# A change to a kernel

A Trainium2 kernel in Tile. Each change is traced through the code before it is run; then its result is given, and at the end why.

## The inputs

The reference program's inputs, by name, type and shape:

~~~text
x: float32 [8, 256, 256]
ctx_2048: float32 [8, 256, 512]
itok_Bx1_68_817: int32 [8, 1]
mask_BxS2_fk1: float32 [8, 256]
mask_BxS2_ik0: int32 [8, 256]
mask_BxS2_if0: int32 [8, 256]
L0_attn_wq_w: float32 [256, 256]
L0_attn_wk_w: float32 [256, 256]
L0_attn_wv_w: float32 [256, 256]
L0_attn_q_norm_w: float32 [256]
L0_attn_k_norm_w: float32 [256]
L0_attn_alpha_w: float32 [1, 16384]
L0_attn_theta_w: float32 [1, 16384]
L0_attn_eta_w: float32 [1, 16384]
L0_attn_mem_w0: float32 [512, 256]
L0_attn_mem_w1: float32 [256, 512]
L0_attn_mem_ln_w: float32 [256]
L0_xattn_W_src: float32 [512, 512]
L0_xattn_b_src: float32 [512]
L0_xattn_W_tgt: float32 [256, 256]
L0_xattn_b_tgt: float32 [256]
L0_xattn_W_out: float32 [256, 512]
L0_xattn_b_out: float32 [256]
L0_ffn_Wg: float32 [8, 256, 256]
L0_ffn_Wu: float32 [8, 256, 256]
L0_ffn_Wd: float32 [8, 256, 256]
L0_ffn_Wr: float32 [256, 8]
L0_ffn_temperature: float32 [1]
L1_attn_W_toP: float32 [256, 128]
L1_attn_W_U: float32 [256, 128, 4]
L1_attn_W_F: float32 [256, 128]
L1_attn_W_V: float32 [128, 4]
L1_attn_W_lam: float32 [128, 64]
L1_attn_B_mat: float32 [128, 64]
L1_attn_C_mat: float32 [64, 128]
L1_attn_W_fromP: float32 [128, 256]
L1_xattn_b: float32 [256]
L1_ffn_router_w: float32 [32, 256]
L1_ffn_router_bias: float32 [32]
L1_ffn_gate_w: float32 [32, 128, 256]
L1_ffn_up_w: float32 [32, 128, 256]
L1_ffn_down_w: float32 [32, 256, 128]
L1_ffn_sgate_w: float32 [512, 256]
L1_ffn_sup_w: float32 [512, 256]
L1_ffn_sdown_w: float32 [256, 512]
L2_attn_Wq: float32 [256, 256]
L2_attn_Wk: float32 [256, 256]
L2_attn_Wv: float32 [256, 256]
L2_attn_Wo: float32 [256, 256]
L2_attn_ln_w: float32 [256]
L2_attn_ln_b: float32 [256]
L2_xattn_b: float32 [1]
L2_ffn_w_gate: int32 [768, 256]
L2_ffn_w_up: int32 [768, 256]
L2_ffn_w_down: int32 [256, 768]
L3_attn_Wq: float32 [256, 256]
L3_attn_bq: float32 [256]
L3_attn_Wk: float32 [256, 256]
L3_attn_bk: float32 [256]
L3_attn_Wv: float32 [256, 256]
L3_attn_bv: float32 [256]
L3_attn_Wo: float32 [256, 256]
L3_attn_bo: float32 [256]
L3_attn_Wq_lsr: float32 [16, 16, 32]
L3_attn_Wk_lsr: float32 [16, 16, 32]
L3_xattn_W_in: float32 [256, 256]
L3_xattn_b_in: float32 [256]
L3_xattn_g_res: float32 [256]
L3_xattn_g_init: float32 [512]
L3_ffn_w1: float32 [256, 1024]
L3_ffn_b1: float32 [1024]
L3_ffn_w2: float32 [1024, 256]
L3_ffn_b2: float32 [256]
~~~

## The kernel

This version passes the check below. Parts that the changes do not touch are left out, as marked.

~~~python
import math
from contextlib import ExitStack
import numpy as np
import concourse.bass as bass
import concourse.tile as tile
from concourse import mybir
from concourse._compat import with_exitstack
from concourse.masks import make_identity
F32 = mybir.dt.float32
I32 = mybir.dt.int32
BF16 = mybir.dt.bfloat16
FP16 = mybir.dt.float16
# ... lines 13 to 17 left out
P = 128
B, S, D = 8, 256, 256
N = B * S
NT = N // P
# ... lines 22 to 31 left out
def k_of(ap, k):
    return ap.rearrange("p (k n) -> p k n", k=k)
# ... lines 34 to 47 left out
class Decoder:
    def __init__(self, ctx, tc, dram, out):
        self.tc, self.nc, self.dram, self.out = tc, tc.nc, dram, out
        nc = self.nc
        pool = lambda name, bufs, **kw: ctx.enter_context(tc.tile_pool(name=name, bufs=bufs, **kw))
        self.const = pool("const", 1)
        self.res = pool("res", 1)
        self.ring = pool("ring", RING)
        self.small = pool("small", 3)
# ... lines 57 to 63 stand in the diff
            nc.sync.dma_start(xb, dram["x"][b].rearrange("(h p) d -> p h d", p=P))
            self.x.append(xb)
        self.xn = self.res.tile([P, NT, D], F32, tag="xn", name="xn")
        self.xnT = self.res.tile([P, 2, N], F32, tag="xnT", name="xnT")
# ... lines 68 to 75 stand in the diff
        self.tri = self.const.tile([P, 3, P], BF16, tag="tri", name="tri")
        nc.gpsimd.tensor_copy(self.tri[:, 0, :], self.ident)
        nc.gpsimd.tensor_copy(self.tri[:, 1:3, :].rearrange("p a s -> p (a s)"), self.cst[:, C_CAUSAL : C_CAUSAL + S])
    def filled(self, name, shape, value):
        t = self.const.tile(shape, F32, tag=name, name=name)
        self.nc.vector.memset(t, value)
        return t
    def weights(self, src, dtype=F32):
        n = src.shape[1]
# ... lines 85 to 89 left out
    def row(self, name, pool, dtype=F32):
        shape = [P, self.dram[name].shape[1]]
        t = pool.tile(shape, dtype, tag=f"row_{name}", name=f"row_{name}", bufs=1)
        self.nc.scalar.dma_start(t, self.dram[name].to_broadcast(shape))
        return t
    def plain(self, name, pool):
        src = self.dram[name]
        t = pool.tile(list(src.shape), F32, tag=f"in_{name}", name=f"in_{name}", bufs=1)
        self.nc.scalar.dma_start(t, src)
        return t
    def banks(self, tc, name):
        ctx = ExitStack()
        pool = lambda n, bufs: ctx.enter_context(
            tc.tile_pool(name=f"{name}_{n}", bufs=bufs, space=PSUM, reuse_waits="tile")
        )
        heads = name in ("l0_xattn", "l1_xattn", "l2_xattn", "l3_attn")
# ... lines 106 to 110 left out
    def turned(self, *shape):
        flat = self.ps_t.tile([P, 512], F32, tag="tp", name="tp")[:, : math.prod(shape)]
        axes = " ".join("abc"[: len(shape)])
        sizes = dict(zip("abc", shape))
        return flat.rearrange(f"p ({axes}) -> p {axes}", **sizes)
    def bank(self, *shape):
        return self.ps_m.tile([P, *shape], F32, tag="mm", name="mm")
    def mm(self, out, *pairs):
        for i, (lhsT, rhs) in enumerate(pairs):
            self.pe(self.nc.tensor.matmul(out, lhsT=lhsT, rhs=rhs, start=i == 0, stop=i == len(pairs) - 1))
    def pe(self, ins):
# ... lines 122 to 128 stand in the diff
        if self.flip and self.pinned != "both":
            self.nc.vector.tensor_copy(dst, src)
        else:
            self.nc.scalar.copy(dst, src)
    def transposed(self, dst, srcs):
        for g in range(0, len(srcs), 4):
            part = srcs[g : g + 4]
            ps = self.ps_t.tile([P, 512], F32, tag="tp", name="tp")
# ... lines 137 to 178 stand in the diff
    def wides(self, pool, name, bufs, dh, ones=()):
        R = 32 if dh == 16 else 64
        out = []
        for i in range(bufs):
            t = pool.tile([P, 2, 512 // R, R], F32, tag=f"{name}{i}", name=f"{name}{i}", bufs=1)
            self.nc.gpsimd.memset(t, 0.0)
            for c in ones:
                self.nc.gpsimd.memset(t[:, :, :, c], 1.0)
            out.append(t)
        return out
    def groups(self, *parts):
        ps = self.turned(len(parts), S)
        for i, (dst, wide, g) in enumerate(parts):
# ... lines 192 to 196 left out
        for i, (dst, wide, g) in enumerate(parts):
            self.nc.scalar.copy(dst, ps[:, i, :])
    def attend(self, pool, nh, dh, prepare, finish, scale=1.0, causal=False):
        nc = self.nc
        R = 32 if dh == 16 else 64
        hp = P // R
        halves = hp == 4
# ... lines 204 to 207 left out
        at = lambda slot, fn: todo.setdefault(slot, []).append(fn)
        state, banks, ps, live_p, sums = {}, {}, {}, {}, {}
# ... lines 210 to 213 left out
        def masked(bank, cols, which):
            out = bank.rearrange("p (x s) -> p x s", s=P)[:, 0 : cols // P + 1 : cols // P, :]
            mask = self.tri[:, which : which + 1, :].to_broadcast([P, 2, P])
# ... lines 217 to 282 left out
        def divide(G):
# ... lines 284 to 290 left out
            for t in range(2):
                self.pe(nc.tensor.transpose(flat[:, t, :], oT[:, t * P : (t + 1) * P], self.ident))
            rden = self.small.tile([P, 2, hp], F32, tag="rden", name="rden")
            self.dve(nc.vector.reciprocal(rden, pt[:, :, :, dh]))
            self.dve(nc.vector.tensor_tensor(
                o[:, :, g * hp * dh : (g + 1) * hp * dh].rearrange("p t (h d) -> p t h d", d=dh),
                pt[:, :, :, :dh], rden.unsqueeze(3).to_broadcast([P, 2, hp, dh]), ALU.mult,
# ... lines 298 to 305 stand in the diff
                if 0 <= G < total // hp:
                    if i == 0:
                        qTs[G] = pool.tile([P, S], F32, tag="qT", name="qT", bufs=8)
                    parts.append((qTs[G], state[G * hp // nh][0], G % 4))
            if parts:
                self.groups(*parts)
        def ready(b, value):
            state[b] = value
        for b in range(B):
            for before, fn in prepare(b):
                at(b * nh - before, lambda b=b, fn=fn: ready(b, fn()))
        count = total // hp
        for G in range(-6, count + 6):
            def together(G=G):
                turn(G + 2, G - 1)
                if 0 <= G - 4 < count:
                    divide(G - 4)
                if 0 <= G - 3 < count:
# ... lines 324 to 330 stand in the diff
            m = n - lag
            if halves:
# ... lines 333 to 337 left out
            for fn in todo.pop(n, ()):
                fn()
            now[0] += 1
        self.pinned = False
# ... lines 342 to 346 left out
    def top_k(self, pool, s, e, k):
# ... lines 348 to 362 left out
        nc.vector.tensor_tensor(count, count, room.unsqueeze(2).to_broadcast([P, NT, e]), ALU.is_le)
# ... lines 364 to 366 left out
    def normalise(self, pool, w, least):
        nc = self.nc
        e = w.shape[2]
        total = pool.tile([P, NT], F32, tag="total", name="total")
        nc.vector.tensor_reduce(total, w, axis=AX.X, op=ALU.add)
# ... lines 372 to 381 stand in the diff
            if i == 0:
                accs[blk] = self.ps_a.tile([P, 4, D], F32, tag="acc", name="acc")
            acc = accs[blk]
            for t in range(4):
                self.pe(nc.tensor.matmul(
                    acc[:, t, :], lhsT=hT[:, t * P : (t + 1) * P], rhs=units[i][2],
                    start=i == 0 and t % 2 == 0, stop=i == len(units) - 1 and t % 2 == 1,
                ))
            if i < len(units) - 1:
                return
            if weight is None:
                for j in range(2):
                    self.add_to_x(2 * blk + j, None, acc[:, 2 * j : 2 * j + 2, :])
            else:
                for j in range(4):
# ... lines 397 to 403 stand in the diff
                self.mm(g, *[(gate[:, k, :], self.xnT[:, k, cols]) for k in range(2)])
                self.mm(u, *[(up[:, k, :], self.xnT[:, k, cols]) for k in range(2)])
                hT = pool.tile([P, 512], F32, tag="hT", name="hT", bufs=2)
                nc.scalar.activation(hT, g, AF.Silu)
                nc.vector.tensor_tensor(hT, hT, u, ALU.mult)
                if last:
                    narrow(*last)
                last = blk, i, hT
                yield
        narrow(*last)
        yield
    def l0_attn(self):
# ... lines 416 to 422 stand in the diff
            new = lambda tag, *shape: one.tile([P, *shape], F32, tag=tag, name=tag)
            twice = lambda tag, *shape: two.tile([P, *shape], F32, tag=tag, name=tag)
            small = lambda tag, *shape: few.tile([P, *shape], F32, tag=tag, name=tag)
            w0T, w1T, w1 = new("w0T", 2, 512), new("w1T", 4, D), new("w1", 2, 512)
            nc.scalar.dma_start(w0T, k_of(dram["l0a_w0T"], 2))
            nc.scalar.dma_start(w1T, k_of(dram["l0a_w1T"], 4))
            nc.scalar.dma_start(w1, k_of(dram["l0a_w1"], 2))
            ln = self.row("l0a_ln", one)
            qnw, knw = self.row("l0a_qnw", one), self.row("l0a_knw", one)
            s0, s1, sl = new("s0", 2, 512), new("s1", 4, D), new("sl", D)
            root, minus = new("root", 1), new("minus", 4)
# ... lines 434 to 443 left out
            def bank(*shape):
                flat = self.bank(512)[:, : math.prod(shape)]
                return flat.rearrange("p (a b) -> p a b", b=shape[1]) if len(shape) > 1 else flat
# ... lines 447 to 454 left out
            for n in range(B + 1):
                if n < B:
                    stats, mv, rstd = small("stats", 2, 6), small("fmv", 2, 2), small("frs", 2)
# ... lines 458 to 462 left out
                if n > 0:
                    b = n - 1
                    mv, rstd = mvs.pop(b)
# ... lines 466 to 470 left out
                    tp = bank(4, P)
# ... lines 472 to 486 left out
            def keys(c):
# ... lines 488 to 509 left out
                for k in range(2):
                    tp = bank(4, P)
# ... lines 512 to 555 left out
            scalar.activation(ab, ab, AF.Sigmoid, scale=1.0 / B)
            vector.tensor_scalar(beta, ab[:, 0], -1.0, 1.0, op0=ALU.mult, op1=ALU.add)
            eta = ab[:, 1]
            def queries(ts):
                for t in ts:
# ... lines 561 to 567 stand in the diff
                        yield
                for u in ts[::4]:
                    ss, rs = small("ss", 4), small("rs", 4)
                    for i in range(4):
                        scalar.activation(self.junk[:, :D], self.xn[:, u + i, :], AF.Square, accum_out=ss[:, i : i + 1])
                    inverse_root(rs, ss, 1.0 / D, 1e-6)
# ... lines 574 to 578 left out
                    for k in range(2):
                        tp = bank(4, P)
# ... lines 581 to 587 left out
            def chunk(c):
                at = lambda a: a[:, c // 2, c % 2 : c % 2 + 1]
# ... lines 590 to 593 left out
                ss, r, a, m, mb = (small(n, 4) for n in ("css", "cr", "ca", "cm", "cb"))
# ... lines 595 to 599 left out
                dw0 = [self.ps_t.tile([P, 512], F32, tag="tp", name="tp") for _ in range(2)]
# ... lines 601 to 603 left out
                def turn(i):
                    tp = bank(4, P)
                    for j in range(4):
                        tensor.transpose(tp[:, j, :], h[:, i, j * P : (j + 1) * P], self.ident)
                    hT[i] = twice("hT", 4, P)
                    scalar.copy(hT[i], tp)
# ... lines 610 to 712 left out
                for k in range(2):
                    tp = bank(4, P)
# ... lines 715 to 720 left out
            for c in range(4):
                train = chunk(c)
                for n in range(10):
# ... lines 724 to 728 left out
                    if c in (1, 2) and 4 <= n < 7:
                        next(made[c + 1])
                    if c == 3 and 4 <= n:
                        next(asked[0], None)
                next(train)
                fill = made[c + 2] if c < 2 else asked[c - 2]
                next(fill)
                next(train)
# ... lines 737 to 745 stand in the diff
                if j == 0:
                    hTs[blk] = new(("sg", "h")[blk % 2], 4, 512)
                scalar.activation(hTs[blk][:, j, :], ps, AF.Silu)
            def answer(blk, i):
                ps = self.ps_t.tile([P, 512], F32, tag="tp", name="tp")[:, :D]
                product(ps, *[(hTs[blk][:, j, i * P : (i + 1) * P], w1T[:, j, :]) for j in range(4)])
                ss, r = small("ass", 1), small("ar", 1)
# ... lines 753 to 780 stand in the diff
        bsrc, btgt, bout = (self.row(f"l0x_b{n}", pool) for n in ("src", "tgt", "out"))
        mcol = self.plain("l0x_mask", pool)
        gone = pool.tile([P, NT], F32, tag="gone", name="gone", bufs=1)
        nc.vector.tensor_scalar(gone, mcol, 0.0, -BIG, op0=ALU.is_equal, op1=ALU.mult)
        qs = self.wides(pool, "q", 3, 32, [32])
        ks = self.wides(pool, "k", 2, 32, [33])
# ... lines 787 to 799 stand in the diff
                kv = self.bank(512)
                cT = live["cT"]
                skv = pool.tile([P, 512], F32, tag="skv", name="skv")
                sq = pool.tile([P, D], F32, tag="sq", name="sq")
# ... lines 804 to 815 stand in the diff
                self.groups(*[(live["kT"][:, i, :], k, i) for i in (g, g + 1)])
                return q, live["kT"], v
            return [
                (11, load), (9, lambda: project(0)), (8, lambda: project(1)),
                (6, lambda: turn(0)), (4, lambda: turn(2)),
            ]
        def finish(b, o, later):
            xT = self.xnT[:, :, b * S : (b + 1) * S]
            oT = pool.tile([P, 2, S], F32, tag="oT", name="oT")
            def out():
                po = self.bank(2, D)
                for t in range(2):
                    ts = slice(t * P, (t + 1) * P)
                    self.mm(
                        po[:, t, :], *[(xT[:, k, ts], wout[:, k, :]) for k in range(2)],
                        *[(oT[:, k, ts], wout[:, 2 + k, :]) for k in range(2)],
                    )
                self.add_to_x(b, None, po)
            later(2, lambda: self.features(oT, o))
            later(3, out)
            return 4
        self.attend(pool, 8, 32, prepare, finish, 1.0 / math.sqrt(32))
# ... lines 838 to 844 stand in the diff
        lg = self.bank(NT, E)
        for t in range(NT):
            self.mm(lg[:, t, :], *[(self.xnT[:, k, t * P : (t + 1) * P], wr[:, k, :]) for k in range(2)])
        new = lambda tag: pool.tile([P, NT, E], F32, tag=tag, name=tag, bufs=1)
# ... lines 849 to 857 left out
        nc.scalar.activation(w, dist, AF.Exp, scale=-1.0 / 0.1)
        nc.scalar.activation(fb, dist, AF.Exp, scale=-1.0 / 0.3)
# ... lines 860 to 867 left out
        nc.vector.tensor_tensor(fb, fb, w, ALU.subtract)
# ... lines 869 to 871 left out
        for e in range(E):
            t = self.weights(dram["l0f_w"][e])
            gate, up, down = (k_of(t[:, 512 * i : 512 * (i + 1)], 2) for i in range(3))
            units = []
# ... lines 876 to 885 stand in the diff
        w2 = self.weights(dram["l1a_w2"])
        wlam, bmat, cmat, wfrom = w2[:, :64], w2[:, 64:128], w2[:, 128:256], w2[:, 256:512]
        wv = self.row("l1a_wv", pool).rearrange("p (n a) -> p n a", a=4)
# ... lines 889 to 893 left out
        for blk in range(4):
# ... lines 895 to 911 left out
            for j in range(2):
                js, cols = slice(64 * j, 64 * j + 64), slice(j * S, (j + 1) * S)
                pc = self.bank(S)
                self.mm(pc, (cmat[js, :], st[js, :]))
                nc.vector.tensor_tensor(tT[:, cols], tT[:, cols], pc, ALU.add)
            for j in range(2):
                po = self.bank(2, D)
# ... lines 919 to 929 stand in the diff
            def start():
                kT = pool.tile([P, 4, S], F32, tag="kT", name="kT", bufs=3)
                nc.sync.dma_start(kT, k_of(dram[f"ctxK{dh}"], 4)[:, :, b * S : (b + 1) * S])
                for j in range(P // R):
                    at = R * j + dh
                    nc.sync.dma_start(kT[at : at + 1], mask[b : b + 1].unsqueeze(1).to_broadcast([1, 4, S]))
                v = pool.tile([P, 2, 256 // dh, R], F32, tag="v", name="v", bufs=3)
                nc.sync.dma_start(v, dram[f"ctxV{dh}"][b].rearrange("(t p) (h r) -> p t h r", p=P, r=R))
                for t in range(2):
                    xt = self.x[b][:, t, :].rearrange("p (h d) -> p h d", d=dh)
                    c = slice(2 * b + t, 2 * b + t + 1)
                    nc.gpsimd.tensor_scalar(
                        q[:, t, :, :dh], xt, mv[:, 2 * b + t, 0:1], rstd[:, c], op0=ALU.subtract, op1=ALU.mult
                    )
                return q, kT, v
            return [(14 if dh == 16 else 7, start)]
        def finish(b, o, later):
            nc.gpsimd.tensor_tensor(self.x[b], self.x[b], o, ALU.add)
            return 3
        self.attend(pool, 256 // dh, dh, prepare, finish)
    def l1_xattn(self, pool):
        nc, dram = self.nc, self.dram
        bias = pool.tile([B, S], F32, tag="bias", name="bias", bufs=1)
        nc.scalar.dma_start(bias, dram["l1x_b"].to_broadcast([B, S]))
# ... lines 954 to 957 left out
        mask = pool.tile([B, S], F32, tag="mask", name="mask", bufs=1)
        nc.vector.tensor_scalar(
# ... lines 960 to 966 stand in the diff
        tiles = N * K // P + E
        hbm, keep = self.hbm, self.between
        xd = hbm.tile([N, D], F32, tag="xd", name="xd")
        yd = hbm.tile([tiles * P, D], F32, tag="yd", name="yd")
        wall = pool.tile([P, E * 768], F32, tag="wall", name="wall", bufs=1)
        shared = [self.weights(dram["l1f_s"][i]) for i in range(2)]
        place = keep.tile([P, NT * K], I32, tag="place", name="place")
# ... lines 974 to 980 stand in the diff
            )
        for c in range(8):
            cols = slice(c * 3072, (c + 1) * 3072)
            tc.keep_in_program_order(nc.sync.dma_start(wall[:, cols], dram["l1f_w"][:, cols]))
        units = []
        for t in shared:
            for j in range(2):
                at = lambda n: t[:, 768 * j + 256 * n : 768 * j + 256 * (n + 1)]
                units.append((k_of(at(0), 2), k_of(at(1), 2), at(2)))
        work = self.expert_steps(pool, units)
        with tc.tile_pool(name="l1f_route", bufs=1, reuse_waits="tile") as route:
            self.pinned = True
            steps = self.route(route, place, token, who, w4)
# ... lines 994 to 1002 left out
        for _ in work:
            pass
        self.results = yd, place, w4
    def expert_results(self, pool, b):
        _, vector, _, gpsimd = self.in_order
        yd, place, w4 = self.results
        K = w4.shape[2]
# ... lines 1010 to 1020 left out
    def gather(self, dst, src, rows, engine=None):
# ... lines 1022 to 1024 left out
    def route(self, pool, place, token, who, w4):
        nc, dram = self.nc, self.dram
        E, K, T = 32, 4, token.shape[1]
# ... lines 1028 to 1062 left out
        at = new("at", NT, E)
        nc.vector.tensor_tensor(at, num.rearrange("p e t -> p t e"), rank, ALU.add)
        nc.vector.scalar_tensor_tensor(at, at, 1.0, top, op0=ALU.add, op1=ALU.mult)
# ... lines 1066 to 1074 left out
        iota = self.cst[:, C_IOTA : C_IOTA + S]
# ... lines 1076 to 1122 left out
        def turn(i):
            xg = pool.tile([P, D], F32, tag="xg", name="xg", bufs=6)
            self.gather(xg, xd, token[:, i : i + 1])
            ps = self.turned(2, P)
            for k in range(2):
                self.pe(nc.tensor.transpose(ps[:, k, :], xg[:, k * P : (k + 1) * P], self.ident))
            xT = pool.tile([P, 2, P], F32, tag="xT", name="xT")
            nc.vector.tensor_copy(xT, ps)
            live[i] = xT
# ... lines 1132 to 1158 left out
        self.pinned = True
# ... lines 1160 to 1163 left out
        self.pinned = False
# ... lines 1165 to 1168 left out
        vector.tensor_reduce(s, blocks, axis=AX.X, op=ALU.max, apply_absolute_value=True)
# ... lines 1170 to 1172 left out
    def e4m3(self, pool, vector, scalar, dst, src):
# ... lines 1174 to 1184 left out
        vector.tensor_tensor(y, y, m, ALU.subtract)
        yield
        for j in range(nb):
            scalar.activation(dst[:, j, :], y[:, j, :], AF.Identity, scale=s[:, j : j + 1])
        yield
    def l2_attn(self, pool):
        nc, dram = self.nc, self.dram
        lnw, lnb = self.row("l2a_lnw", pool), self.row("l2a_lnb", pool)
# ... lines 1193 to 1202 stand in the diff
        rnd = self.slot()
        blocks = lambda a, i: a.rearrange("p (n i) -> p n i", i=P)[:, 4 * i : 4 * i + 4]
        for i in range(4):
            yield from self.e4m3(pool, vector, scalar, blocks(rnd, i), blocks(raw, i))
        r4 = rnd.rearrange("p (w o i) -> p w o i", w=4, o=2)
        for k in range(2):
            for w in range(0, 4, 2):
                tp = self.ps_t.tile([P, 512], F32, tag="tp", name="tp")
# ... lines 1211 to 1214 left out
    def rounded_attention(self, pool, b, wk, lnw, lnb, root):
        tensor, vector, scalar, gpsimd = self.in_order
        small = lambda tag, *shape: self.small.tile([P, *shape], F32, tag=tag, name=tag)
        new = lambda tag, bufs, *shape: pool.tile([P, *shape], F32, tag=tag, name=tag, bufs=bufs)
        def moments(src):
            stats, mv = small("fst", 2, 6), small("fmv", 2, 2)
            for t in range(2):
                vector.bn_stats(stats[:, t, :], src[:, t, :])
                vector.bn_aggr(mv[:, t, :], stats[:, t, :])
            return mv
        def inverse_root(mv):
            rstd = small("frs", 2)
# ... lines 1227 to 1229 left out
        def turned(src):
            tp = self.ps_t.tile([P, 4, P], F32, tag="tp", name="tp")
            for i, block in enumerate(src):
                tensor.transpose(tp[:, i, :], block, self.ident)
            return tp
# ... lines 1235 to 1241 left out
        mv = moments(self.x[b])
        yield
        rstd = inverse_root(mv)
# ... lines 1245 to 1252 left out
        mv = moments(xb)
        yield
        rstd = inverse_root(mv)
# ... lines 1256 to 1261 left out
        tp = turned(of(xb))
# ... lines 1263 to 1268 left out
        pqk, pv, a, q8, scale = {}, {}, {}, {}, {}
# ... lines 1270 to 1304 left out
        tp = turned([a[0][:, i // 2, i % 2, :] for i in range(4)])
# ... lines 1306 to 1309 left out
        tp = turned([a[1][:, i // 2, i % 2, :] for i in range(4)])
# ... lines 1311 to 1313 left out
        ps = self.bank(2, S)
# ... lines 1315 to 1318 left out
        vector.tensor_reduce(nm, ps, axis=AX.X, op=ALU.max)
# ... lines 1320 to 1327 left out
        tp = turned(of(p))
# ... lines 1329 to 1343 left out
        tp = turned(of(o))
        yield
        oT = new("oT", 2, 2, S)
        scalar.copy(flat(oT), tp.rearrange("p i s -> p (i s)"))
        yield
        po = self.bank(2, D)
        for t in range(2):
# ... lines 1351 to 1356 stand in the diff
        nc.scalar.dma_start(bias, dram["l2x_b"].to_broadcast([B, 1]))
        mi = pool.tile([B, S], I32, tag="mi", name="mi", bufs=1)
        nc.scalar.dma_start(mi, dram["mask_i"])
# ... lines 1360 to 1369 stand in the diff
            w = raw.bitcast(F32)
            nc.vector.tensor_scalar_mul(w[:, :1536], raw[:, :1536], 1.0 / 127.0)
            parts.append(w[:, :1536])
        gate, up, down = k_of(parts[0], 2), k_of(parts[1], 2), k_of(parts[2], 6)
        units = []
# ... lines 1375 to 1384 stand in the diff
        wk = k_of(self.weights(dram["l3a_wk"])[:, :1024], 2)
        lsr = self.plain("l3a_lsr", pool)
        bq, bkw = self.plain("l3a_bq", pool), self.plain("l3a_bkw", pool)
        bv, bo = self.row("l3a_bv", pool), self.row("l3a_bo", pool)
        bqv = pool.tile([P, 512], F32, tag="bqv", name="bqv", bufs=1)
        nc.gpsimd.tensor_copy(bqv[:, D:], bv)
        nc.vector.tensor_tensor(
            bkw, bkw, self.cst[:, C_ONE17 : C_ONE17 + 1].to_broadcast([P, 4]), ALU.add
# ... lines 1393 to 1400 left out
        heads = self.cst[:, C_HEADS : C_HEADS + P].unsqueeze(1).to_broadcast([P, 2, P])
# ... lines 1402 to 1411 left out
        two = lambda r: r.unsqueeze(1).to_broadcast([P, 2, D])
# ... lines 1413 to 1442 left out
        def finish(b, o, later):
            oT = pool.tile([P, 2, S], F32, tag="oT", name="oT")
            def out():
                po = self.bank(2, D)
                for t in range(2):
                    self.mm(po[:, t, :], *[(oT[:, k, t * P : (t + 1) * P], wo[:, k, :]) for k in range(2)])
                self.add_to_x(b, None, po)
            later(2, lambda: self.features(oT, o))
            later(4, out)
            return 6
        self.attend(pool, 16, 16, prepare, finish, 1.0 / math.sqrt(32.0), causal=True)
    def l3_xattn(self, pool):
        nc, dram = self.nc, self.dram
# ... lines 1456 to 1489 stand in the diff
        nc.vector.tensor_tensor_scan(end, one[:B, :], lf, -1.0, op0=ALU.mult, op1=ALU.add)
        nc.vector.tensor_scalar(lf, end, 0.0, float(S), op0=ALU.is_lt, op1=ALU.mult)
        nc.vector.tensor_tensor(end, end, lf, ALU.add)
        idx = pool.tile([P, 2, B], F32, tag="idx", name="idx", bufs=1)
        pi = self.bank(2, B)
        for k in range(2):
            nc.tensor.transpose(pi[:, k, :], end[:, k * P : (k + 1) * P], self.ident[:B, :B])
        nc.vector.tensor_copy(idx, pi)
        iota = self.cst[:, C_IOTA : C_IOTA + S]
        decay = k_of(self.cst[:, C_DECAY : C_DECAY + 2 * S], 2)
        for b in range(B):
# ... lines 1501 to 1519 stand in the diff
            nc.vector.tensor_scalar(plug, plug, 0.0, float(S - 1), op0=ALU.max, op1=ALU.min)
            for k in range(2):
                nc.vector.tensor_scalar(
                    hit[:, k, :], plug, self.cst[:, C_PIDX + k : C_PIDX + k + 1], None, op0=ALU.is_equal
                )
            po = self.bank(2, D)
            for t in range(2):
                ts = slice(t * P, (t + 1) * P)
# ... lines 1528 to 1543 stand in the diff
                ps = self.bank(512)
                self.mm(ps, *[(w1[:, k, i * P : (i + 1) * P], self.xnT[:, k, bass.ts(blk, 512)]) for k in range(2)])
                nc.scalar.activation(hT[:, i, :], ps, AF.Relu, bias=b1[:, i : i + 1])
            for j in range(2):
                po = self.bank(2, D)
                for t in range(2):
# ... lines 1550 to 1556 stand in the diff
        for b in range(B):
# ... lines 1558 to 1564 stand in the diff
            with tc.tile_pool(name="l1f_hbm", bufs=1, space=bass.MemoryType.DRAM) as self.hbm:
                self.layers(self.l1_ffn, self.l2_attn)
        self.layers(self.l2_xattn, self.l2_ffn, self.l3_attn, self.l3_xattn, self.l3_ffn)
        self.store()
# ... lines 1569 to 1574 stand in the diff
                    layer(pool)
@with_exitstack
def decoder_kernel(ctx: ExitStack, tc: tile.TileContext, dram, out):
    Decoder(ctx, tc, dram, out).run()
# ... lines 1579 to 1600 left out
def laid_out(i):
    cat = lambda *parts: np.concatenate(parts, axis=1)
    T = lambda a: np.swapaxes(a, -1, -2)
    ctx = i["ctx_2048"]
    ctxT = ctx.reshape(N, 512).T
    kw, vw = {}, {}
    for dh, R in ((16, 32), (32, 64)):
# ... lines 1608 to 1625 left out
    both = lambda g, u: np.concatenate([T(g).reshape(-1, 2, P, g.shape[-2]), T(u).reshape(-1, 2, P, g.shape[-2])], axis=3)
# ... lines 1627 to 1703 left out
    dram = {
        k[3:]: nc.dram_tensor(k, a.shape, mybir.dt.from_np(a.dtype), kind="ExternalInput").ap()
        for k, a in arrays.items()
    }
# ... lines 1708 to 1712 left out
~~~

## The check

Each version is built for the chip and then run in the instruction-level simulator with its race detector on. The run must end, and the outputs must be finite and agree with the reference within bounds. A version can fail by a data race, a semaphore race, a deadlock, NaN or inf, wrong values, a read of memory that it has not written, or a refusal by the build. The simulator fills memory that was never written with NaN and refuses most reads of bytes that still belong to an earlier tile. Tile gives a tile its slot at its first write; tiles of one tag take their slots in the order in which the code first writes them, while other ready work may be reordered; a deadlock over slots is found when the kernel is built. The race detector takes semaphore waits and drains, with what follows from them, as order. Queue order serves between TensorE's matmuls and transposes, except in the row-tile case below; on another engine it does not order a compute instruction's write after an earlier compute instruction's read, whatever the distance. It also counts as data races, when nothing orders them, two engines on one PSUM bank and 32-partition quadrant, reads included; two matmuls from different row tiles of one tiling mode into one bank and quadrant; and two Pool instructions in which different Q7 cores both read or both write the same 16 partitions, the cores being counted from each operand's start partition. A wait on an engine's compute instruction covers its earlier compute instructions. Most reads of SBUF or PSUM bytes last written under another tensor's name are refused, padding included.

## Change 1, to the kernel above

~~~diff
--- before.py
+++ after.py
@@ -57,7 +57,7 @@
         self.in_order = [InOrder(tc, e) for e in (nc.tensor, nc.vector, nc.scalar, nc.gpsimd)]
         self.flip = 0
         self.side = "left"
-        self.pinned, self.measured = False, None
+        self.pinned, self.next, self.ready = False, None, None
         self.x = []
         for b in range(B):
             xb = self.res.tile([P, 2, D], F32, tag=f"x{b}", name=f"x{b}")
@@ -68,8 +68,8 @@
         self.ident = self.const.tile([P, P], F32, tag="ident", name="ident")
         make_identity(nc, self.ident)
         self.ones = self.filled("ones", [P, P], 1.0)
+        self.minus = self.filled("minus", [P, 2], -0.5)
         self.eps5 = self.filled("eps5", [P, 1], 1e-5)
-        self.eps6 = self.filled("eps6", [P, 1], 1e-6)
         self.junk = self.const.tile([P, 512], F32, tag="junk", name="junk")
         self.cst = self.const.tile([P, C_END], F32, tag="cst", name="cst")
         nc.scalar.dma_start(self.cst, dram["consts"])
@@ -122,7 +122,7 @@
         if self.pinned:
             self.tc.keep_in_program_order(ins)
     def dve(self, ins):
-        if self.pinned == "both":
+        if self.pinned in ("both", "all"):
             self.tc.keep_in_program_order(ins)
     def evac(self, dst, src):
         self.flip ^= 1
@@ -137,42 +137,47 @@
             for i, src in enumerate(part):
                 self.pe(self.nc.tensor.transpose(ps[:, i * P : (i + 1) * P], src, self.ident))
             self.evac(dst[:, g * P : (g + len(part)) * P], ps[:, : len(part) * P])
-    def rsqrt(self, dst, src, scale, eps):
-        self.nc.scalar.activation(dst, src, AF.Sqrt, bias=eps, scale=scale)
-        self.nc.vector.reciprocal(dst, dst)
     def tile_of(self, t):
         return self.x[t // 2][:, t % 2, :]
-    def measure(self, b, h):
-        stats = self.small.tile([P, 6], F32, tag="stats", name="stats")
-        self.dve(self.nc.vector.bn_stats(stats, self.x[b][:, h, :]))
-        self.dve(self.nc.vector.bn_aggr(self.measured[:, 2 * b + h, :], stats))
-    def moments(self):
-        if self.measured is None:
-            self.measured = self.small.tile([P, NT, 2], F32, tag="mv", name="mv", bufs=2)
-            for b in range(B):
-                for h in range(2):
-                    self.measure(b, h)
-        mv, self.measured = self.measured, None
-        rstd = self.small.tile([P, NT], F32, tag="rstd", name="rstd", bufs=1)
-        self.rsqrt(rstd, mv[:, :, 1], 1.0, self.eps5)
-        return mv, rstd
-    def centred(self, dst, src, mv, rstd, t):
-        self.nc.vector.tensor_scalar(
-            dst, src, mv[:, t, 0:1], rstd[:, t : t + 1], op0=ALU.subtract, op1=ALU.mult
-        )
-    def norm(self, transpose=True):
-        mv, rstd = self.moments()
-        for t in range(NT):
-            self.centred(self.xn[:, t, :], self.tile_of(t), mv, rstd, t)
-        if transpose:
-            self.transpose_xn()
-    def transpose_xn(self):
-        for k in range(2):
-            for g in range(4):
-                self.transposed(
-                    self.xnT[:, k, g * 512 : (g + 1) * 512],
-                    [self.xn[:, 4 * g + i, k * P : (k + 1) * P] for i in range(4)],
+    def engines(self):
+        nc, ordered = self.nc, {"all": 4, "both": 2, True: 1, False: 0}[self.pinned]
+        free = nc.tensor, nc.vector, nc.scalar, nc.gpsimd
+        return (*self.in_order[:ordered], *free[ordered:])
+    def follow(self, kind):
+        self.ready, self.next = self.next, None
+        if kind:
+            mv = self.small.tile([P, NT, 2], F32, tag="mv", name="mv", bufs=2)
+            self.next = kind, mv, self.small.tile([P, NT], F32, tag="rstd", name="rstd", bufs=2)
+    def following(self, b, bank=None):
+        if not self.next:
+            return []
+        (scale, eps, whole), mv, rstd = self.next
+        ts = slice(2 * b, 2 * b + 2)
+        def measure(h):
+            _, vector, _, _ = self.engines()
+            stats = self.small.tile([P, 6], F32, tag="stats", name="stats")
+            vector.bn_stats(stats, self.x[b][:, h, :])
+            vector.bn_aggr(mv[:, 2 * b + h, :], stats)
+        def root():
+            _, _, _, gpsimd = self.engines()
+            gpsimd.tensor_scalar(rstd[:, ts], mv[:, ts, 1], scale, eps, op0=ALU.mult, op1=ALU.add)
+            gpsimd.tensor_tensor(rstd[:, ts], rstd[:, ts], self.minus, ALU.pow)
+        def centre():
+            _, vector, _, _ = self.engines()
+            for t in range(2 * b, 2 * b + 2):
+                vector.tensor_scalar(
+                    self.xn[:, t, :], self.tile_of(t), mv[:, t, 0:1], rstd[:, t : t + 1],
+                    op0=ALU.subtract, op1=ALU.mult,
                 )
+        def turn():
+            tensor, _, scalar, _ = self.engines()
+            tp = bank(4, P) if bank else self.turned(4, P)
+            for i in range(4):
+                k, t = i // 2, i % 2
+                tensor.transpose(tp[:, i, :], self.xn[:, 2 * b + t, k * P : (k + 1) * P], self.ident)
+            scalar.copy(self.xnT[:, :, b * S : (b + 1) * S], tp.rearrange("p (k t) s -> p k (t s)", k=2))
+        steps = [lambda: measure(0), lambda: measure(1), root]
+        return steps + [centre, turn] if whole else steps
     def add_to_x(self, b, h, value):
         xt = self.x[b] if h is None else self.x[b][:, h, :]
         self.dve(self.nc.vector.tensor_tensor(xt, xt, value, ALU.add))
@@ -298,8 +303,8 @@
             ))
             if g == 3:
                 done = finish(b, sums.pop(("o", b)), lambda wait, fn: at(now[0] + wait, fn))
-                for t in range(2):
-                    at(now[0] + done + 2 * t, lambda t=t: self.measure(b, t))
+                for wait, fn in zip((0, 2, 3, 6, 8) if halves else (0, 1, 1, 3, 4), self.following(b)):
+                    at(now[0] + done + wait, fn)
         def turn(*Gs):
             parts = []
             for i, G in enumerate(Gs):
@@ -324,7 +329,6 @@
                     blend(G - 3)
             at(G * hp + hp - 1, together)
         self.pinned = "both"
-        self.measured = self.small.tile([P, NT, 2], F32, tag="mv", name="mv", bufs=2)
         now = [min(todo)]
         while todo or now[0] <= total + lag + 1:
             n = now[0]
@@ -372,10 +376,10 @@
         nc.vector.tensor_scalar_max(total, total, least)
         nc.vector.reciprocal(total, total)
         nc.vector.tensor_tensor(w, w, total.unsqueeze(2).to_broadcast([P, NT, e]), ALU.mult)
-    def experts(self, pool, units, weight=None):
-        for _ in self.expert_steps(pool, units, weight):
+    def experts(self, pool, units, weight=None, final=False):
+        for _ in self.expert_steps(pool, units, weight, final):
             pass
-    def expert_steps(self, pool, units, weight=None, blocks=range(4)):
+    def expert_steps(self, pool, units, weight=None, final=False):
         nc = self.nc
         accs, last = {}, None
         def narrow(blk, i, hT):
@@ -397,7 +401,11 @@
                     t = 4 * blk + j
                     xt = self.tile_of(t)
                     nc.vector.scalar_tensor_tensor(xt, acc[:, j, :], weight[:, t, :], xt, op0=ALU.mult, op1=ALU.add)
-        for blk in blocks:
+            if final:
+                for b in (2 * blk, 2 * blk + 1):
+                    for step in self.following(b):
+                        step()
+        for blk in range(4):
             cols = bass.ts(blk, 512)
             for i, (gate, up, _) in enumerate(units):
                 g, u = self.bank(512), self.bank(512)
@@ -416,7 +424,8 @@
         nc, tc, dram = self.nc, self.tc, self.dram
         tensor, vector, scalar, gpsimd = self.in_order
         pool = lambda n: tc.tile_pool(name=f"l0a{n}", bufs=n, reuse_waits="tile")
-        with pool(1) as one, pool(2) as two, pool(3) as few:
+        with pool(1) as one, pool(3) as few, ExitStack() as training:
+            two = training.enter_context(pool(2))
             w = self.weights(dram["l0a_w"])
             wq, wkv = k_of(w[:, :512], 2), k_of(w[:, 512:1536], 2)
             gates = k_of(self.weights(dram["l0a_gates"])[:, :384], 2)
@@ -561,7 +570,7 @@
                     q = self.xn[:, t, :]
                     ps = bank(D)
                     product(ps, *[(self.xnT[:, k, t * P : (t + 1) * P], wq[:, k, :]) for k in range(2)])
-                    sgq = twice("sgq", D)
+                    sgq = few.tile([P, D], F32, tag="sgq", name="sgq", bufs=2)
                     scalar.activation(sgq, ps, AF.Sigmoid)
                     vector.tensor_tensor(q, sgq, ps, ALU.mult)
                     if t % 2 == 1:
@@ -737,9 +746,9 @@
                 for n in range(3):
                     next(fill)
                 left = train
-            self.pinned = "both"
-            self.measured = self.small.tile([P, NT, 2], F32, tag="mv", name="mv", bufs=2)
-            hTs = {}
+            training.close()
+            self.pinned = "all"
+            hTs, steps, later = {}, {}, {}
             def ask(blk, j):
                 ps = bank(512)
                 product(ps, *[(w0T[:, k, j * P : (j + 1) * P], self.xnT[:, k, blk * 512 : (blk + 1) * 512]) for k in range(2)])
@@ -753,28 +762,35 @@
                 scalar.activation(self.junk[:, :D], ps, AF.Square, accum_out=ss)
                 inverse_root(r, ss, 1.0 / D, 1e-6)
                 return ps, r
-            def add(t, ps, r):
-                u = twice("u", D)
+            def add(n, t, ps, r):
+                u = few.tile([P, D], F32, tag="sgq", name="sgq", bufs=2)
                 vector.scalar_tensor_tensor(u, ps, r, ln, op0=ALU.mult, op1=ALU.mult)
                 xt = self.tile_of(t)
                 vector.tensor_tensor(xt, xt, u, ALU.add)
-                self.measure(t // 2, t % 2)
+                if t % 2 == 0:
+                    steps[t // 2] = self.following(t // 2, bank)
+                for step in steps[t // 2][2 * (t % 2) : 1 + 2 * (t % 2)]:
+                    step()
+                if t % 2 == 1:
+                    for wait, step in enumerate(steps[t // 2][3:]):
+                        later[n + 1 + wait] = step
             waiting = []
-            for blk in range(5):
+            for blk in range(6):
                 for j in range(4):
+                    n = 4 * blk + j
                     if blk < 4:
                         ask(blk, j)
                     if blk < 2:
                         next(asked[1], None)
-                    if blk > 0:
-                        waiting.append((4 * (blk - 1) + j, *answer(blk - 1, j)))
-                    if len(waiting) > 1:
-                        add(*waiting.pop(0))
-            add(*waiting.pop(0))
+                    if 0 < blk < 5:
+                        waiting.append((n - 4, *answer(blk - 1, j)))
+                    if n in later:
+                        later.pop(n)()
+                    if len(waiting) > (blk < 5):
+                        add(n, *waiting.pop(0))
             self.pinned = False
     def l0_xattn(self, pool):
         nc, dram = self.nc, self.dram
-        self.norm()
         wsrc = k_of(self.weights(dram["l0x_wsrc"]), 4)
         w = self.weights(dram["l0x_w"])
         wtgt, wout = k_of(w[:, :512], 2), k_of(w[:, 512:1536], 4)
@@ -787,13 +803,14 @@
         vs = self.wides(pool, "v", 3, 32, [32])
         two = lambda a: a.unsqueeze(1).to_broadcast([P, 2, a.shape[1]])
         heads = lambda a: a.rearrange("p (h d) -> p h d", d=32)
+        gpsimd = self.in_order[3]
         def prepare(b):
             q, k, v = qs[b % 3], ks[b % 2], vs[b % 3]
             live = {}
             def load():
                 live["cT"] = cT = pool.tile([P, 4, S], F32, tag="cT", name="cT")
-                nc.gpsimd.dma_start(cT, k_of(dram["ctxT"], 4)[:, :, b * S : (b + 1) * S])
-                nc.gpsimd.tensor_tensor(self.x[b], self.x[b], two(bout), ALU.add)
+                nc.sync.dma_start(cT, k_of(dram["ctxT"], 4)[:, :, b * S : (b + 1) * S])
+                gpsimd.tensor_tensor(self.x[b], self.x[b], two(bout), ALU.add)
             def project(t):
                 m = slice(2 * b + t, 2 * b + t + 1)
                 at = b * S + t * P
@@ -804,12 +821,12 @@
                 self.mm(kv, *[(cT[:, i, t * P : (t + 1) * P], wsrc[:, i, :]) for i in range(4)])
                 self.dve(nc.vector.tensor_tensor(skv, kv, bsrc, ALU.add))
                 for dst, src in ((k, skv[:, :D]), (v, skv[:, D:])):
-                    nc.gpsimd.tensor_scalar_mul(dst[:, t, :, :32], heads(src), mcol[:, m])
-                nc.gpsimd.tensor_copy(k[:, t, :, 32], gone[:, m].to_broadcast([P, 8]))
+                    gpsimd.tensor_scalar_mul(dst[:, t, :, :32], heads(src), mcol[:, m])
+                gpsimd.tensor_copy(k[:, t, :, 32], gone[:, m].to_broadcast([P, 8]))
                 pq = self.bank(D)
                 self.mm(pq, *[(self.xnT[:, i, at : at + P], wtgt[:, i, :]) for i in range(2)])
                 self.dve(nc.vector.tensor_tensor(sq, pq, btgt, ALU.add))
-                nc.gpsimd.tensor_scalar_mul(q[:, t, :, :32], heads(sq), mcol[:, m])
+                gpsimd.tensor_scalar_mul(q[:, t, :, :32], heads(sq), mcol[:, m])
             def turn(g):
                 if g == 0:
                     live["kT"] = pool.tile([P, 4, S], F32, tag="kT", name="kT", bufs=3)
@@ -838,7 +855,6 @@
     def l0_ffn(self, pool):
         nc, dram = self.nc, self.dram
         E = 8
-        self.norm()
         wr = k_of(self.plain("l0f_wr", pool), 2)
         temp = self.row("l0f_temp", pool)
         nc.vector.reciprocal(temp, temp)
@@ -876,10 +892,9 @@
             for i in range(2):
                 cols = slice(i * P, (i + 1) * P)
                 units.append((gate[:, :, cols], up[:, :, cols], down[:, i, :]))
-            self.experts(pool, units, w[:, :, e : e + 1])
+            self.experts(pool, units, w[:, :, e : e + 1], final=e == E - 1)
     def l1_attn(self, pool):
         nc, dram = self.nc, self.dram
-        self.norm()
         w = self.weights(dram["l1a_w"])
         wp, wf = k_of(w[:, :256], 2), k_of(w[:, 256:512], 2)
         wu = w[:, 512:1536].rearrange("p (k n a) -> p k n a", k=2, a=4)
@@ -919,11 +934,12 @@
                 for t in range(2):
                     self.mm(po[:, t, :], (tT[:, j * S + t * P : j * S + (t + 1) * P], wfrom))
                 self.add_to_x(2 * blk + j, None, po)
-    def memory(self, pool, dh, mask, scale):
+                for step in self.following(2 * blk + j):
+                    step()
+    def memory(self, pool, dh, mask):
         nc, dram = self.nc, self.dram
         R = 32 if dh == 16 else 64
-        mv, rstd = self.moments()
-        nc.vector.tensor_scalar_mul(rstd, rstd, scale)
+        _, mv, rstd = self.ready
         qs = self.wides(pool, "q", 3, dh, [dh])
         def prepare(b):
             q = qs[b % 3]
@@ -960,7 +976,7 @@
             mask, self.cst[:B, C_IOTA : C_IOTA + S], lens, -1.0e12, op0=ALU.is_ge, op1=ALU.mult
         )
         nc.vector.tensor_tensor(mask, mask, bias, ALU.add)
-        self.memory(pool, 16, mask, 0.25)
+        self.memory(pool, 16, mask)
     def l1_ffn(self, pool):
         nc, tc, dram = self.nc, self.tc, self.dram
         E, K = 32, 4
@@ -974,7 +990,6 @@
         token = pool.tile([P, tiles], I32, tag="token", name="token", bufs=1)
         who = pool.tile([1, P], I32, tag="who", name="who", bufs=1)
         w4 = keep.tile([P, NT, K], F32, tag="w4", name="w4")
-        self.norm()
         for b in range(B):
             nc.sync.dma_start(
                 xd[b * S : (b + 1) * S].rearrange("(h p) d -> p h d", p=P), self.xn[:, 2 * b : 2 * b + 2, :]
@@ -1193,10 +1208,12 @@
         root = pool.tile([P, 2], F32, tag="root", name="root", bufs=1)
         nc.gpsimd.memset(root, -0.5)
         wT = self.slot()
+        self.pinned = "all"
         staggered(
             (0, self.rounded_weights(pool, wT)),
             *((10 * b, self.rounded_attention(pool, b, k_of(wT, 2), lnw, lnb, root)) for b in range(B)),
         )
+        self.pinned = False
     def rounded_weights(self, pool, wT):
         tensor, vector, scalar, _ = self.in_order
         raw = self.weights(self.dram["l2a_w"])
@@ -1351,6 +1368,9 @@
             product(po[:, t, :], *[(oT[:, k, half(t)], wk[:, k, 768:]) for k in range(2)])
         yield
         vector.tensor_tensor(self.x[b], self.x[b], po, ALU.add)
+        for step in self.following(b):
+            step()
+            yield
     def l2_xattn(self, pool):
         nc, dram = self.nc, self.dram
         bias = pool.tile([B, 1], F32, tag="bias", name="bias", bufs=1)
@@ -1360,10 +1380,9 @@
         mask = pool.tile([B, S], F32, tag="mask", name="mask", bufs=1)
         nc.vector.tensor_scalar(mask, mi, 1.0, BIG, op0=ALU.subtract, op1=ALU.mult)
         nc.vector.tensor_scalar(mask, mask, bias, None, op0=ALU.add)
-        self.memory(pool, 32, mask, 32.0**-0.5)
+        self.memory(pool, 32, mask)
     def l2_ffn(self, pool):
         nc, dram = self.nc, self.dram
-        self.norm()
         parts = []
         for i in range(3):
             raw = self.weights(dram["l2f_w"][i], I32)
@@ -1375,10 +1394,9 @@
         for i in range(6):
             cols = slice(i * P, (i + 1) * P)
             units.append((gate[:, :, cols], up[:, :, cols], down[:, i, :]))
-        self.experts(pool, units)
+        self.experts(pool, units, final=True)
     def l3_attn(self, pool):
         nc, dram = self.nc, self.dram
-        self.norm()
         w = self.weights(dram["l3a_w"])
         wq, wo = k_of(w[:, :512], 2), k_of(w[:, 512:1024], 2)
         wqv = k_of(w[:, 1024:2048], 2)
@@ -1456,34 +1474,31 @@
         ctx_sb = []
         for b in range(B):
             c = pool.tile([P, 2, 512], F32, tag=f"ctx{b}", name=f"ctx{b}", bufs=1)
-            nc.gpsimd.dma_start(c, dram["ctx"][b].rearrange("(h p) d -> p h d", p=P))
+            nc.sync.dma_start(c, dram["ctx"][b].rearrange("(h p) d -> p h d", p=P))
             ctx_sb.append(c)
-        self.norm(transpose=False)
         w = self.weights(dram["l3x_w"])
         win = k_of(w[:, :512], 2)
         gcol = self.plain("l3x_gcol", pool)
         for k in range(2):
             nc.vector.tensor_scalar_mul(win[:, k, :], win[:, k, :], gcol[:, k : k + 1])
-        brow = self.plain("l3x_brow", pool)
+        brow = self.row("l3x_brow", pool)
         logp = np.float32(-0.001)
         dt = np.float32(-np.log(-np.expm1(logp)))
         ginit = self.row("l3x_ginit", pool)
         nc.vector.tensor_scalar(
             ginit, ginit, float(np.float32(1.0) / dt), float(dt * np.exp(logp)), op0=ALU.mult, op1=ALU.mult
         )
-        ss = pool.tile([P, 2, NT], F32, tag="ss", name="ss", bufs=1)
+        ss = pool.tile([P, NT], F32, tag="ss", name="ss", bufs=1)
         for t in range(NT):
-            nc.scalar.activation(self.junk[:, :D], self.xn[:, t, :], AF.Square, accum_out=ss[:, 0, t : t + 1])
-            nc.scalar.activation(self.junk, ctx_sb[t // 2][:, t % 2, :], AF.Square, accum_out=ss[:, 1, t : t + 1])
-        self.rsqrt(ss[:, 0, :], ss[:, 0, :], 1.0 / D, self.eps5)
-        self.rsqrt(ss[:, 1, :], ss[:, 1, :], 1.0 / 512, self.eps5)
-        for t in range(NT):
-            nc.vector.tensor_scalar_mul(self.xn[:, t, :], self.xn[:, t, :], ss[:, 0, t : t + 1])
-        self.transpose_xn()
+            nc.scalar.activation(self.junk, ctx_sb[t // 2][:, t % 2, :], AF.Square, accum_out=ss[:, t : t + 1])
+        nc.scalar.activation(ss, ss, AF.Sqrt, bias=self.eps5, scale=1.0 / 512)
+        nc.vector.reciprocal(ss, ss)
         li = pool.tile([B, S], I32, tag="li", name="li", bufs=1)
         nc.scalar.dma_start(li, dram["patch_lens"])
         lf = pool.tile([B, S], F32, tag="lf", name="lf", bufs=1)
         end = pool.tile([B, S], F32, tag="end", name="end", bufs=1)
+        ones16 = pool.tile([P, P], FP16, tag="ones16", name="ones16", bufs=1)
+        nc.vector.memset(ones16, 1.0)
         one = pool.tile([P, S], F32, tag="one", name="one", bufs=1)
         nc.vector.memset(one, 1.0)
         nc.vector.tensor_copy(lf, li)
@@ -1501,19 +1516,20 @@
             u = pool.tile([P, 2, D], F32, tag="u", name="u")
             for t in range(2):
                 nc.vector.scalar_tensor_tensor(
-                    u[:, t, :], ctx_sb[b][:, t, :D], ss[:, 1, 2 * b + t : 2 * b + t + 1], ginit,
+                    u[:, t, :], ctx_sb[b][:, t, :D], ss[:, 2 * b + t : 2 * b + t + 1], ginit,
                     op0=ALU.mult, op1=ALU.mult,
                 )
             pd = self.bank(2, D)
             for t in range(2):
                 self.mm(pd[:, t, :], *[(decay[:, s, t * P : (t + 1) * P], u[:, s, :]) for s in range(t + 1)])
             dep = pool.tile([P, 2, D], F32, tag="dep", name="dep")
-            self.evac(dep, pd)
+            nc.vector.tensor_tensor(dep, pd, brow.unsqueeze(1).to_broadcast([P, 2, D]), ALU.add)
             hit = pool.tile([P, 2, S], F32, tag="hit", name="hit")
+            ends = pool.tile([P, 2, S], FP16, tag="ends", name="ends")
             for k in range(2):
-                nc.vector.tensor_scalar(hit[:, k, :], iota, idx[:, k, b : b + 1], None, op0=ALU.is_equal)
+                nc.vector.tensor_scalar(ends[:, k, :], iota, idx[:, k, b : b + 1], None, op0=ALU.is_equal)
             pc = self.bank(S)
-            self.mm(pc, *[(self.ones, hit[:, k, :]) for k in range(2)])
+            self.mm(pc, *[(ones16, ends[:, k, :]) for k in range(2)])
             plug = pool.tile([P, S], F32, tag="plug", name="plug")
             nc.vector.tensor_scalar_min(plug, pc, 1.0)
             nc.vector.tensor_tensor_scan(plug, one, plug, -1.0, op0=ALU.mult, op1=ALU.add)
@@ -1528,16 +1544,19 @@
                 at = b * S + t * P
                 self.mm(
                     po[:, t, :], *[(self.xnT[:, k, at : at + P], win[:, k, :]) for k in range(2)],
-                    *[(hit[:, k, ts], dep[:, k, :]) for k in range(2)], (self.ones[:1, :], brow),
+                    *[(hit[:, k, ts], dep[:, k, :]) for k in range(2)],
                 )
             self.add_to_x(b, None, po)
+            for step in self.following(b):
+                step()
     def l3_ffn(self, pool):
         nc, dram = self.nc, self.dram
-        self.norm()
         w1 = k_of(self.weights(dram["l3f_w1"]), 2)
         w2 = k_of(self.weights(dram["l3f_w2"]), 8)
         b1 = self.plain("l3f_b1", pool)
-        b2 = self.plain("l3f_b2", pool)
+        b2 = self.row("l3f_b2", pool)
+        for b in range(B):
+            nc.gpsimd.tensor_tensor(self.x[b], self.x[b], b2.unsqueeze(1).to_broadcast([P, 2, D]), ALU.add)
         for blk in range(4):
             hT = pool.tile([P, 8, 512], F32, tag="fh", name="fh")
             for i in range(8):
@@ -1550,7 +1569,6 @@
                     c = (2 * j + t) * P
                     self.mm(
                         po[:, t, :], *[(hT[:, i, c : c + P], w2[:, i, :]) for i in range(8)],
-                        (self.ones[:1, :], b2),
                     )
                 self.add_to_x(2 * blk + j, None, po)
     def store(self):
@@ -1558,7 +1576,14 @@
             self.nc.sync.dma_start(self.out[b].rearrange("(h p) d -> p h d", p=P), self.x[b])
     def run(self):
         tc = self.tc
+        plain, twice = (1.0, 1e-5, True), (1.0 + 1e-5, 1e-10, True)
+        asking = lambda dh: (float(dh), dh * 1e-5, False)
+        self.follows = {
+            "l0_attn": plain, "l0_xattn": plain, "l0_ffn": plain, "l1_attn": asking(16), "l1_xattn": plain,
+            "l2_attn": asking(32), "l2_xattn": plain, "l2_ffn": plain, "l3_attn": twice, "l3_xattn": plain,
+        }
         with self.banks(tc, "l0_attn"):
+            self.follow(plain)
             self.l0_attn()
         self.layers(self.l0_xattn, self.l0_ffn, self.l1_attn, self.l1_xattn)
         with tc.tile_pool(name="between", bufs=1, reuse_waits="tile") as self.between:
@@ -1569,6 +1594,7 @@
     def layers(self, *layers):
         for layer in layers:
             name = layer.__name__
+            self.follow(self.follows.get(name))
             with self.banks(self.tc, name):
                 self.side = "right" if self.side == "left" else "left"
                 with self.tc.tile_pool(name=name, bufs=2, side=self.side, reuse_waits="tile") as pool:
~~~

### Trace

**1. Hunks in order.**
- `__init__`: `self.measured` gives way to `self.next, self.ready`; `minus` [P,2] = -0.5 replaces `eps6`.
- `dve`: also orders under "all".
- `rsqrt`, `measure`, `moments`, `centred`, `norm` and `transpose_xn` go; `engines`, `follow` and `following` come. They touch `mv` and `rstd` (tags in `small`, bufs 2), `stats`, `xn`, `xnT` and PSUM `tp`.
- `attend`: schedules `following(b)` steps; its `mv` tile goes.
- `experts`/`expert_steps`: `final` replaces `blocks`.
- `l0_attn`: pool `two` closes early; `sgq` and `u` move to `few`; `add` takes `n` and runs steps; the loop has 6 blocks.
- `l0_xattn`: Pool instructions in order, `cT` loaded from the SP queue.
- `l0_ffn`, `l1_attn`, `l1_ffn`, `l2_ffn`, `l3_attn`: `norm` removed, and steps added in `l0_ffn`, `l1_attn` and `l2_ffn`.
- `memory`: reads `self.ready`, loses `scale`.
- `l2_attn`: `pinned = "all"`, steps appended per batch.
- `l3_xattn`: single `ss`, FP16 `ends`/`ones16`, `brow` added into `dep`.
- `l3_ffn`: `b2` as a row added by Pool.
- `run`/`layers`: `follow` per layer.

**2. `follow` bookkeeping.** Does each consumer get the right pair? `run` calls `self.follow(plain)` before `l0_attn`, so `next` is pair 0. `layers` calls `self.follow(self.follows.get(name))`, giving pair 1 in `l0_xattn`, pair 2 in `l0_ffn` and pair 3 (asking 16) in `l1_attn`. In `l1_xattn`, `ready` is pair 3 and `_, mv, rstd = self.ready` unpacks three items. `l1_ffn` gets None; `l2_attn` gets asking(32), and `l2_xattn` reads that. Two slots cover one pair being read while the next is written. This agrees.

**3. Arithmetic of the kinds.** Old `memory` used 0.25/sqrt(var+1e-5), which equals (16·var+16e-5)^-0.5; `asking(16)` gives that, and 32 likewise. For `twice`, an RMS norm after a LayerNorm gives 1/sqrt(var·(1+1e-5)+1e-10), matching `(1.0 + 1e-5, 1e-10, True)`. The constants hold.

**4. The steps list.** `steps = [lambda: measure(0), lambda: measure(1), root]`, then `centre, turn` when `whole`. Indices: 0 measure half 0, 1 measure half 1, 2 root, 3 centre, 4 turn. `measure(h)` is the only printed writer of `mv[:, 2 * b + h, :]`. `root` reads `mv[:, ts, 1]` with `ts = slice(2*b, 2*b+2)`, so both halves must have been measured before it.

**5. `add` in `l0_attn`, by hand.** The slice is `steps[t // 2][2 * (t % 2) : 1 + 2 * (t % 2)]`.
- t=0: `steps[0]` is built; the slice is [0:1], so `measure(0)` runs and writes `mv[:, 0, :]`.
- t=1: the slice is [2:3], so only `root` runs. Index 1, `measure(1)`, is in neither slice.
- Then `enumerate(steps[t // 2][3:])` queues centre at n+1 and turn at n+2.

Is index 1 run elsewhere? `later` receives only indices 3 and 4, and no other printed line uses the list. At t=8 and t=9 (b=4) the slices are again [0:1] and [2:3]; at t=14 and t=15 (b=7) the same. So `mv[:, 1, :]`, `mv[:, 3, :]`, … `mv[:, 15, :]` are never written in this layer.

**6. What the read meets.** Could those bytes hold something valid? The tile is made in `follow` with tag `mv`, bufs 2, in `small`, and pair 0 is the first tile of that tag that the printed code creates. Its only writes before `root` are `bn_aggr(mv[:, 2 * b + h, :], stats)` with h=0. For b=0, `gpsimd.tensor_scalar(rstd[:, ts], mv[:, ts, 1], scale, eps, ...)` reads columns 0 and 1, the second never written. The simulator holds NaN there. `rstd[:, 1]` would be NaN, then `centre` would write NaN to `xn[:, 1, :]` and `turn` would carry it into `xnT`. The Pool read comes first. It depends on no schedule: the slice is fixed Python.

**7. Index `n` of the late steps.** With blk=1, j=0, n=4: `waiting` gets t=0, and one entry is not more than True (1). At n=5, add(5, 0); at n=6, add(6, 1) queues `later[7]` and `later[8]`. At n=19 t=14 is added; at n=20 (blk=5), `len > False` adds t=15 and queues 21 and 22; both are reached before n=23. Nothing collides: each odd t comes two trips after the last, and `later[n+1]`, `later[n+2]` are distinct. The loop length is right.

**8. Does `attend` skip a step too?** `zip((0, 2, 3, 6, 8) if halves else (0, 1, 1, 3, 4), self.following(b))` covers all five in order. For `l0_xattn`, `done` is 4 and the x update sits at wait 3; measures come at 4 and 5, root at 5, centre at 7, turn at 8. `out`, which reads `xnT`, is at 3, earlier. Only `l0_attn` slices the list.

**9. Other callers.** `expert_steps`, `l1_attn`, `rounded_attention` and `l3_xattn` iterate the complete list. In `final`, `narrow` for blk 0 runs after blk 1's first projection; `turn` writes only blk 0's columns of `xnT`, already consumed by the same expert's last unit.

**10. Operand legality.** `root` runs on Pool with SBUF operands only. `turn` copies PSUM to SBUF on ScalarE. `dep` is a VectorE add with one PSUM input (`pd`) and one SBUF input, within the Trainium skill's PSUM rule of at most one PSUM tensor input per VectorE instruction. `ones16` and `ends` are both FP16 holding 0/1, with exact sums in fp32.

**11. `brow` and `b2`.** `hit` comes from `is_equal` of a clamped `plug` with a partition index; provided `plug` is an integer, as sums of 0/1 give, each column has a single 1 over the two k, so a bias inside `dep` is added once. `b2` is added once per batch before `add_to_x`. Both are equivalent.

**12. Pool close.** `training.close()` ends `two`, last opened, and `sgq`/`u` now come from `few`. Whether the omitted lines among 574 to 587 still use `twice` is not printed.

**13. Weighing.** The certain fault is step 5: `measure(1)` is skipped for every batch in `l0_attn`, so `root` reads half its variances from bytes that no instruction wrote. It arises in the first layer, ahead of all later layers' changes. NaN downstream is the consequence, while the unwritten read is the first event. The forecast is a read of never-written memory, with NaN as the nearest alternative label.

Verdict before the run: it reads memory that it has not written, or goes out of bounds (chance of passing: 3 in 100).

### Result

The version read memory that it had not written, or went out of bounds.

~~~text
RuntimeError: Attempt to read data for sbuf tensor mv_114 (id: 23) accessed memory that's partially uninitialized
~~~

## Trying a fix

Step 5 found this fault, and step 6 its read. The message's `mv_114` fits the `mv` tile that `follow` creates; "partially uninitialized" fits a tile with only its even rows measured. The odd-`t` slice must also supply index 1, before `root`.

~~~diff
--- before.py
+++ after.py
@@ -770,5 +770,5 @@
                 if t % 2 == 0:
                     steps[t // 2] = self.following(t // 2, bank)
-                for step in steps[t // 2][2 * (t % 2) : 1 + 2 * (t % 2)]:
+                for step in steps[t // 2][t % 2 : 1 + 2 * (t % 2)]:
                     step()
                 if t % 2 == 1:
~~~

For even `t` the slice stays [0:1]; for odd `t` it becomes [1:3], so `measure(1)` runs after the second half of `x` is updated and before `root`. Indices 3 and 4 still go to `later`. One more `stats` tile per batch rotates through `small`, with no added space. The main risk is a later fault that the first one hid, in a layer with the new ordering or in left-out lines. Chance of passing: 85 in 100.

The patched version passed the check.

The run confirms that index 1 was the missing step and that no further fault stops the check; no run tested the other hunks alone, and the patched version was not run on a chip. The patch cures the fault: it adds one missing measurement per batch and no ordering beyond what that needs, and gives up no part of the change. No other printed place slices the step list in this way.

## Why change 1 failed

The rule, that most reads of bytes never written are refused, this Pool read among them, comes from the check; the code decides that these bytes are unwritten. Before the change, `add` called `self.measure(t // 2, t % 2)` for every t, which covered both halves.

A chip would be harmed too (not run): by the code, odd tiles would be normalised with whatever mean and variance those bytes held.

The trace in hindsight. The verdict before the run was right. Step 5 decided it by running the slice for t = 0 and t = 1, and step 6 followed the unwritten half to `root`. The patched version differs in the slice alone, so the doubts on `attend`, operand legality and `training.close()` are settled for the simulator. Step 12 rested on left-out lines, and said so.

To carry over. When one call that did a job per tile is replaced by slices of a step list, write out the slice for each parity and check that every index is run once, before the step that reads its result.
